# Edge-vote stage of the GNN mask: one-hot building moved from GpSimd to VectorE, and the winner merge widened to two lanes

A Trainium2 kernel in raw Bass, reviewed for correctness before it was run.

## The reference

~~~python
import numpy as np
import jax
import jax.numpy as jnp
def _softmax(x, axis=-1):
    return jax.nn.softmax(x, axis=axis)
def _gelu(x):
    return jax.nn.gelu(x, approximate=True)
def _silu(x):
    return jax.nn.silu(x)
def _sigmoid(x):
    return jax.nn.sigmoid(x)
def _layernorm(x, axis=-1, eps=1e-05):
    m = jnp.mean(x, axis=axis, keepdims=True)
    v = jnp.var(x, axis=axis, keepdims=True)
    return (x - m) / jnp.sqrt(v + eps)
def _scatter_add(tgt, idx, src, axis=0):
    return tgt.at[idx].add(src)
def _segment_sum(src, seg, n):
    return jax.ops.segment_sum(src, seg, n)
kernel_name = 'mk_gnn_ffn_d1_gnn_r32_be9f9b'
def setup_inputs(seed: int=0):
    np.random.seed(seed)
    _w = jnp.asarray
    def _rec_inputs():
        import jax
        import jax.numpy as jnp
        _gk = jax.random.key(seed)
        x = -0.0005963 + 1.001 * jax.random.normal(jax.random.fold_in(_gk, 1), (96, 1024), jnp.float32)
        src = jax.random.randint(jax.random.fold_in(_gk, 2), (3072,), 0, 96, jnp.int32)
        dst = jax.random.randint(jax.random.fold_in(_gk, 3), (3072,), 0, 96, jnp.int32)
        _o = jnp.argsort(dst, stable=True)
        src = src[_o]
        dst = dst[_o]
        edge_type_5 = jax.random.randint(jax.random.fold_in(_gk, 12), (3072,), 0, 5, jnp.int32)
        return (x, src, dst, edge_type_5)
    x, src, dst, edge_type_5 = _rec_inputs()
    def _L0_gnn_setup():
        import jax, jax.numpy as jnp
        import numpy as np
        N = 96
        E = 3072
        IN_F = 1024
        OUT_F = 1024
        H = 16
        D = OUT_F // H
        NUM_ETYPES = 4
        def _build_mask(edge_index, edge_type, edge_type_weights, dtype):
            src, dst = (edge_index[0], edge_index[1])
            w = jax.nn.softplus(edge_type_weights)
            mask = jnp.full((N, N), -jnp.inf, dtype=dtype)
            mask = mask.at[src, dst].set(w[edge_type - 1])
            diag = jnp.diagonal(mask)
            idx = jnp.arange(N)
            mask = mask.at[idx, idx].set(jnp.where(jnp.isneginf(diag), w[3], diag))
            return mask
        key = jax.random.key(seed)
        ks = jax.random.split(key, 20)
        p = lambda k, shape: jax.random.normal(k, shape, dtype=jnp.float32) * 0.02
        return {'x': jax.random.normal(ks[0], (N, IN_F), dtype=jnp.float32), 'edge_index': jax.random.randint(ks[1], (2, E), 0, N), 'edge_type': jax.random.randint(ks[2], (E,), 1, NUM_ETYPES + 1), 'edge_type_weights': jnp.ones((NUM_ETYPES,), jnp.float32) + 0.1 * jax.random.normal(ks[3], (NUM_ETYPES,), dtype=jnp.float32), 'wq': p(ks[4], (OUT_F, IN_F)), 'bq': p(ks[5], (OUT_F,)), 'wk': p(ks[6], (OUT_F, IN_F)), 'bk': p(ks[7], (OUT_F,)), 'wv': p(ks[8], (OUT_F, IN_F)), 'bv': p(ks[9], (OUT_F,)), 'wiq': p(ks[10], (OUT_F, OUT_F)), 'biq': p(ks[11], (OUT_F,)), 'wik': p(ks[12], (OUT_F, OUT_F)), 'bik': p(ks[13], (OUT_F,)), 'wiv': p(ks[14], (OUT_F, OUT_F)), 'biv': p(ks[15], (OUT_F,)), 'wo': p(ks[16], (OUT_F, OUT_F)), 'bo': p(ks[17], (OUT_F,))}
    _L0_gnn_all = _L0_gnn_setup()
    _L0_gnn_in = {k: v for k, v in _L0_gnn_all.items() if k in ('edge_type_weights', 'wq', 'bq', 'wk', 'bk', 'wv', 'bv', 'wiq', 'biq', 'wik', 'bik', 'wiv', 'biv', 'wo', 'bo')}
    del _L0_gnn_all
    def _L0_ffn_setup():
        import jax, jax.numpy as jnp
        import numpy as np
        B, S, D_IN, D_OUT = (16, 128, 1024, 1024)
        ACT_BITS = 8
        QB = float(2 ** (ACT_BITS - 1) - 1)
        key = jax.random.key(seed)
        k1, k2, k3 = jax.random.split(key, 3)
        x = jax.random.normal(k1, (B, S, D_IN), dtype=jnp.float32)
        ternary_weight = jax.random.randint(k2, (D_OUT, D_IN), 0, 3, dtype=jnp.int32)
        bias = jax.random.normal(k3, (D_OUT,), dtype=jnp.float32)
        act_scale = (jnp.max(jnp.abs(x)) / QB).astype(jnp.float32)
        return {'x': x, 'ternary_weight': ternary_weight, 'bias': bias, 'act_scale': act_scale}
    _L0_ffn_all = _L0_ffn_setup()
    _L0_ffn_in = {k: v for k, v in _L0_ffn_all.items() if k in ('ternary_weight', 'bias', 'act_scale')}
    del _L0_ffn_all
    return {'x': x, 'src': src, 'dst': dst, 'edge_type_5': edge_type_5, 'L0_gnn_edge_type_weights': _L0_gnn_in['edge_type_weights'], 'L0_gnn_wq': _L0_gnn_in['wq'], 'L0_gnn_bq': _L0_gnn_in['bq'], 'L0_gnn_wk': _L0_gnn_in['wk'], 'L0_gnn_bk': _L0_gnn_in['bk'], 'L0_gnn_wv': _L0_gnn_in['wv'], 'L0_gnn_bv': _L0_gnn_in['bv'], 'L0_gnn_wiq': _L0_gnn_in['wiq'], 'L0_gnn_biq': _L0_gnn_in['biq'], 'L0_gnn_wik': _L0_gnn_in['wik'], 'L0_gnn_bik': _L0_gnn_in['bik'], 'L0_gnn_wiv': _L0_gnn_in['wiv'], 'L0_gnn_biv': _L0_gnn_in['biv'], 'L0_gnn_wo': _L0_gnn_in['wo'], 'L0_gnn_bo': _L0_gnn_in['bo'], 'L0_ffn_ternary_weight': _L0_ffn_in['ternary_weight'], 'L0_ffn_bias': _L0_ffn_in['bias'], 'L0_ffn_act_scale': _L0_ffn_in['act_scale']}
def reference(x, src, dst, edge_type_5, L0_gnn_edge_type_weights, L0_gnn_wq, L0_gnn_bq, L0_gnn_wk, L0_gnn_bk, L0_gnn_wv, L0_gnn_bv, L0_gnn_wiq, L0_gnn_biq, L0_gnn_wik, L0_gnn_bik, L0_gnn_wiv, L0_gnn_biv, L0_gnn_wo, L0_gnn_bo, L0_ffn_ternary_weight, L0_ffn_bias, L0_ffn_act_scale):
    import jax
    import jax.numpy as jnp
    def _L0_gnn_ref(x, edge_index, edge_type, edge_type_weights, wq, bq, wk, bk, wv, bv, wiq, biq, wik, bik, wiv, biv, wo, bo):
        import jax, jax.numpy as jnp
        import numpy as np
        N = 96
        E = 3072
        IN_F = 1024
        OUT_F = 1024
        H = 16
        D = OUT_F // H
        NUM_ETYPES = 4
        def _build_mask(edge_index, edge_type, edge_type_weights, dtype):
            src, dst = (edge_index[0], edge_index[1])
            w = jax.nn.softplus(edge_type_weights)
            mask = jnp.full((N, N), -jnp.inf, dtype=dtype)
            mask = mask.at[src, dst].set(w[edge_type - 1])
            diag = jnp.diagonal(mask)
            idx = jnp.arange(N)
            mask = mask.at[idx, idx].set(jnp.where(jnp.isneginf(diag), w[3], diag))
            return mask
        q = x @ wq.T + bq
        k = x @ wk.T + bk
        v = x @ wv.T + bv
        q2 = (q @ wiq.T + biq).reshape(N, H, D).transpose(1, 0, 2)
        k2 = (k @ wik.T + bik).reshape(N, H, D).transpose(1, 0, 2)
        v2 = (v @ wiv.T + biv).reshape(N, H, D).transpose(1, 0, 2)
        mask = _build_mask(edge_index, edge_type, edge_type_weights, x.dtype)
        scale = 1.0 / np.sqrt(D).astype(np.float32)
        scores = jnp.einsum('hnd,hmd->hnm', q2, k2) * scale + mask[None]
        attn = jax.nn.softmax(scores, axis=-1)
        out = jnp.einsum('hnm,hmd->hnd', attn, v2)
        out = out.transpose(1, 0, 2).reshape(N, OUT_F)
        return out @ wo.T + bo
    def _L0_ffn_ref(x, ternary_weight, bias, act_scale):
        import jax, jax.numpy as jnp
        import numpy as np
        B, S, D_IN, D_OUT = (16, 128, 1024, 1024)
        ACT_BITS = 8
        QB = float(2 ** (ACT_BITS - 1) - 1)
        scale = jnp.maximum(act_scale, 1e-05)
        x_int = jnp.clip(jnp.round(x / scale), -QB, QB)
        x_dq = jnp.nan_to_num(x_int * scale, nan=0.0, posinf=10000.0, neginf=-10000.0)
        w = ternary_weight.astype(jnp.float32) - 1.0
        return jnp.einsum('bsi,oi->bso', x_dq, w) + bias
    edge_index = jnp.stack([src, dst])
    x = x + _L0_gnn_ref(_layernorm(x, axis=-1), edge_index, edge_type_5, L0_gnn_edge_type_weights, L0_gnn_wq, L0_gnn_bq, L0_gnn_wk, L0_gnn_bk, L0_gnn_wv, L0_gnn_bv, L0_gnn_wiq, L0_gnn_biq, L0_gnn_wik, L0_gnn_bik, L0_gnn_wiv, L0_gnn_biv, L0_gnn_wo, L0_gnn_bo)
    x = x + _L0_ffn_ref(_layernorm(x, axis=-1)[None], L0_ffn_ternary_weight, L0_ffn_bias, L0_ffn_act_scale)[0]
    return x
_drawn_inputs = setup_inputs
def setup_inputs(seed=0):
    import zlib
    import numpy as np
    out = dict(_drawn_inputs(seed))
    spreads = {}
    factors = {'L0_gnn_edge_type_weights': 15.208,
     'L0_gnn_wq': 4.145,
     'L0_gnn_bq': 8.0,
     'L0_gnn_wk': 4.135,
     'L0_gnn_bk': 64.0,
     'L0_gnn_bv': 4.247,
     'L0_gnn_wiq': 4.161,
     'L0_gnn_biq': 8.0,
     'L0_gnn_wik': 4.166,
     'L0_gnn_bik': 64.0,
     'L0_gnn_biv': 3.364}
    for name, (base, spread) in spreads.items():
        noise = np.random.default_rng([zlib.crc32(name.encode()), seed]).standard_normal(out[name].shape)
        drawn = base * np.exp(spread * noise) if base else spread * noise
        out[name] = jnp.asarray(drawn.astype(out[name].dtype))
    for name, factor in factors.items():
        out[name] = (out[name] * factor).astype(out[name].dtype)
    return out
~~~

## The kernel before

This version passed the check below.

~~~python
from contextlib import ExitStack
import concourse.bass as bass
from concourse import mybir
ALU = mybir.AluOpType
ACT = mybir.ActivationFunctionType
AX = mybir.AxisListType
F32 = mybir.dt.float32
BF16 = mybir.dt.bfloat16
I32 = mybir.dt.int32
U32 = mybir.dt.uint32
P = 128
N = 96
F = 1024
T = F // P
H = 16
D = F // H
E = 3072
EG = 64
NG = E // EG
HG = 4
LN_EPS = 1e-5
SCALE = 1.0 / 8.0
QB = 127.0
ROUND = 1.5 * 2.0 ** 23
NO_EDGE = -3.0e38
BIAS = 0
ETW = 8 * T
ACTS = ETW + 4
SMALL = ACTS + 1
IDENT = 0
IOTA = IDENT + P
RANK = IOTA + N
DIAG = RANK + 1
CONST = DIAG + N
def gnn_ffn(nc, x_t, small, const, edges, w_proj, w_ternary, out):
    ctx = ExitStack()
    with ctx:
        def sb(name, shape, dt=F32):
            return ctx.enter_context(nc.sbuf_tensor(name, shape, dt))
        def bank(name):
            return ctx.enter_context(nc.psum_tensor(name, [P, 512], F32))
        def sem(name):
            return ctx.enter_context(nc.semaphore(name))
        slot_a = sb("slot_a", [P, T, F])
        slot_b = sb("slot_b", [P, T, F])
        slot_c = sb("slot_c", [P, T, F])
        slot_d = sb("slot_d", [P, T, F])
        small_sb = sb("small_sb", [P, SMALL])
        const_sb = sb("const_sb", [P, CONST])
        edges_sb = sb("edges_sb", [EG, 3 * NG], I32)
        ones = sb("ones", [P, P])
        eps = sb("eps", [P, 1])
        x = sb("x", [P, T, N])
        xc = sb("xc", [P, T, N])
        sq = sb("sq", [P, T, N])
        tsum = sb("tsum", [P, N])
        ssum = sb("ssum", [P, N])
        std = sb("std", [P, N])
        rstd = sb("rstd", [P, N])
        xn = sb("xn", [P, T, N])
        qkv = sb("qkv", [P, 3 * T, N])
        q2 = sb("q2", [P, T, N])
        k2 = sb("k2", [P, T, N])
        v2t = sb("v2t", [P, T, N])
        v2 = sb("v2", [N, F])
        att = sb("att", [N, H, N])
        att_t = sb("att_t", [N, H, N])
        outt = sb("outt", [P, T, N])
        x1 = sb("x1", [P, T, N])
        x1b = sb("x1b", [P, T, N])
        xi = sb("xi", [P, T, N], BF16)
        xgood = sb("xgood", [P, T, N], BF16)
        fin = sb("fin", [P, T, N])
        smax = sb("smax", [N, H])
        ssm = sb("ssm", [N, H])
        rsm = sb("rsm", [N, H])
        edges_f = sb("edges_f", [EG, 3 * NG])
        typ3 = sb("typ3", [EG, NG])
        lvl = sb("lvl", [EG, NG])
        vote_w = sb("vote_w", [EG, NG])
        edge_tab = sb("edge_tab", [EG, NG, 3])
        edge_now = sb("edge_now", [EG, 2, 2, 3])
        src_hot = sb("src_hot", [EG, 2, 2, N], BF16)
        dst_hot = sb("dst_hot", [EG, 2, 2, N], BF16)
        blank = sb("blank", [N, 2, N])
        winner = sb("winner", [N, N])
        code = sb("code", [N, N], U32)
        sixth = sb("sixth", [N, N])
        typ = sb("typ", [N, N])
        is_typ = sb("is_typ", [N, 4, N], U32)
        mask = sb("mask", [N, N])
        wsp = sb("wsp", [N, 5, 4])
        scl = sb("scl", [P, 6])
        proj_ps = [bank("proj_ps0"), bank("proj_ps1")]
        mid = [bank(f"mid{i}") for i in range(4)]
        end = [bank("end0"), bank("end1")]
        vote_ps = mid[0:2]
        score_ps = mid
        stat_ps = end[0]
        s_x = sem("s_x")
        s_small = sem("s_small")
        s_const = sem("s_const")
        s_edges = sem("s_edges")
        landed_a = [sem(f"landed_a{j}") for j in range(T)]
        landed_b = [sem(f"landed_b{j}") for j in range(T)]
        landed_c = [sem(f"landed_c{j}") for j in range(T)]
        landed_d = [sem(f"landed_d{j}") for j in range(T)]
        proj_done = sem("proj_done")
        proj_free = sem("proj_free")
        edge_step = sem("edge_step")
        hot_ready = sem("hot_ready")
        votes_done = sem("votes_done")
        votes_free = sem("votes_free")
        pool_step = sem("pool_step")
        dve_step = sem("dve_step")
        act_step = sem("act_step")
        s_tsum = sem("s_tsum")
        s_mean = sem("s_mean")
        s_xc = sem("s_xc")
        s_sq = sem("s_sq")
        s_ssum = sem("s_ssum")
        s_var = sem("s_var")
        s_std = sem("s_std")
        s_xn = sem("s_xn")
        s_etw = sem("s_etw")
        s_scores = sem("s_scores")
        s_shift = sem("s_shift")
        s_exp = sem("s_exp")
        s_att = sem("s_att")
        s_attT = sem("s_attT")
        s_attT_sb = sem("s_attT_sb")
        s_v2 = sem("s_v2")
        s_v2_sb = sem("s_v2_sb")
        s_pv = sem("s_pv")
        s_pv_sb = sem("s_pv_sb")
        s_x1 = sem("s_x1")
        s_tern = sem("s_tern")
        s_xi = sem("s_xi")
        s_ffn = sem("s_ffn")
        s_fin = sem("s_fin")
        s_out = sem("s_out")
        ident = const_sb[:, IDENT:IDENT + P]
        iota = const_sb[0:EG, IOTA:IOTA + N]
        w_bf = slot_c[:, 0:T // 2, :].rearrange("p a b -> p (a b)").bitcast(BF16).rearrange(
            "p (o c) -> p o c", o=T)
        def head(h):
            par, u = h % 2, h // 2
            g = 2 * par + u // HG
            return par, u, g, u % HG, g * HG + u % HG
        block = ctx.enter_context(nc.Block())
        @block.sync
        def _(sp):
            for j in range(T):
                sp.dma_start(slot_a[:, j, :], w_proj[0, j]).then_inc(landed_a[j], 16)
            with sp.Fori(1, 3) as s:
                for j in range(T):
                    sp.wait_ge(proj_done, s * T + (j + 1 - T))
                    sp.dma_start(slot_a[:, j, :], w_proj[bass.ds(s, 1), j].rearrange("a p c -> p (a c)")).then_inc(landed_a[j], 16)
            for j in range(T):
                sp.dma_start(slot_b[:, j, :], w_proj[3, j]).then_inc(landed_b[j], 16)
            for j in range(T):
                sp.dma_start(slot_c[:, j, :], w_proj[4, j]).then_inc(landed_c[j], 16)
            for j in range(T):
                sp.dma_start(slot_d[:, j, :], w_proj[5, j]).then_inc(landed_d[j], 16)
            for j in range(T):
                sp.wait_ge(proj_done, 3 * T + j + 1)
                sp.dma_start(slot_b[:, j, :], w_proj[6, j]).then_inc(landed_b[j], 16)
            for j in range(T):
                sp.wait_ge(proj_done, 2 * T + j + 1)
                sp.dma_start(slot_a[:, j, :].bitcast(I32), w_ternary[j]).then_inc(landed_a[j], 16)
            for o in range(T):
                sp.wait_ge(s_fin, o + 1)
                sp.dma_start(out[:, o, :], fin[:, o, :]).then_inc(s_out, 16)
            sp.wait_ge(s_out, 16 * T)
        @block.gpsimd
        def _(pool):
            n = 0
            pool.wait_ge(s_edges, 16)
            nc.gpsimd.tensor_copy(edges_f[:], edges_sb[:]).then_inc(pool_step, 1)
            etype = edges_f[:, 2 * NG:3 * NG]
            pool.wait_ge(pool_step, 1)
            nc.gpsimd.tensor_scalar(typ3[:], etype, 4.0, None, ALU.is_equal).then_inc(pool_step, 1)
            nc.gpsimd.tensor_scalar(lvl[:], etype, 0.0, 2.5, ALU.is_equal, ALU.mult).then_inc(pool_step, 1)
            pool.wait_ge(pool_step, 3)
            nc.gpsimd.tensor_tensor(lvl[:], lvl[:], typ3[:], ALU.add).then_inc(pool_step, 1)
            pool.wait_ge(pool_step, 4)
            nc.gpsimd.tensor_scalar(typ3[:], typ3[:], -0.5, 0.5, ALU.mult, ALU.add).then_inc(pool_step, 1)
            nc.gpsimd.tensor_scalar(vote_w[:], etype, 0.5, 0.0, ALU.mult, ALU.add).then_inc(pool_step, 1)
            pool.wait_ge(pool_step, 6)
            nc.gpsimd.tensor_tensor(lvl[:], lvl[:], typ3[:], ALU.add).then_inc(pool_step, 1)
            pool.wait_ge(pool_step, 7)
            nc.gpsimd.tensor_tensor(lvl[:], lvl[:], vote_w[:], ALU.add).then_inc(pool_step, 1)
            pool.wait_ge(pool_step, 8)
            pool.wait_ge(s_const, 16)
            nc.gpsimd.tensor_scalar(vote_w[:], lvl[:], const_sb[0:EG, RANK:RANK + 1], 1.0, ALU.mult, ALU.mult).then_inc(pool_step, 1)
            pool.wait_ge(pool_step, 9)
            nc.gpsimd.tensor_copy(edge_tab[:, :, 0], edges_f[:, 0:NG]).then_inc(pool_step, 1)
            nc.gpsimd.tensor_copy(edge_tab[:, :, 1], vote_w[:]).then_inc(pool_step, 1)
            nc.gpsimd.tensor_copy(edge_tab[:, :, 2], edges_f[:, NG:2 * NG]).then_inc(pool_step, 1)
            pool.wait_ge(pool_step, 12)
            with pool.Fori(0, 3) as s:
                for j in range(T):
                    pool.wait_ge(votes_done, s * T + (j + 1))
                    nc.gpsimd.tensor_copy(edge_now[:, j % 2, :, :], edge_tab[:, bass.ds(s * (2 * T) + 2 * j, 2), :]).then_inc(edge_step, 1)
                    pool.wait_ge(edge_step, s * T + (j + 1))
                    pool.nop(nofuse=True)
                    for g in range(2):
                        nc.gpsimd.tensor_scalar(src_hot[:, j % 2, g, :], iota, edge_now[:, j % 2, g, 0:1],
                                                edge_now[:, j % 2, g, 1:2], ALU.is_equal, ALU.mult)
                        last = nc.gpsimd.tensor_scalar(dst_hot[:, j % 2, g, :], iota,
                                                       edge_now[:, j % 2, g, 2:3], 1.0,
                                                       ALU.is_equal, ALU.mult)
                    last.then_inc(hot_ready, 1)
            pool.wait_ge(s_x1, T)
            nc.gpsimd.tensor_tensor(x1b[:], x1[:], small_sb[:, BIAS + 7 * T:BIAS + 8 * T].unsqueeze(2).to_broadcast([P, T, N]),
                                    ALU.add).then_inc(pool_step, 1)
        @block.scalar
        def _(act):
            act.dma_start(x[:], x_t).then_inc(s_x, 16)
            act.dma_start(edges_sb[:], edges).then_inc(s_edges, 16)
            act.dma_start(const_sb[:], const).then_inc(s_const, 16)
            act.dma_start(small_sb[:], small).then_inc(s_small, 16)
            def layernorm(n):
                act.wait_ge(s_xc, n + 1)
                nc.scalar.activation(sq[:], xc[:], ACT.Square).then_inc(s_sq, 1)
                act.wait_ge(s_var, n + 1)
                nc.scalar.activation(std[:], stat_ps[:, N:2 * N], ACT.Sqrt, bias=eps[:, 0:1]).then_inc(s_std, 1)
            layernorm(0)
            act.sem_inc(proj_free, 2)
            act.wait_ge(s_small, 16)
            act.wait_ge(s_etw, 1)
            nc.scalar.activation(wsp[:, 1, :], wsp[:, 0, :], ACT.Exp, scale=-1.0).then_inc(act_step, 1)
            act.wait_ge(act_step, 1)
            nc.scalar.activation(wsp[:, 2, :], wsp[:, 1, :], ACT.Ln, bias=1.0).then_inc(act_step, 1)
            with act.Fori(0, 3) as s:
                for j in range(T):
                    act.wait_ge(proj_done, s * T + (j + 1))
                    nc.scalar.activation(qkv[:, bass.ds(s * T + j, 1), :].rearrange("p a n -> p (a n)"),
                                         proj_ps[j % 2][:, 0:N], ACT.Identity,
                                         bias=small_sb[:, bass.ds(s * T + (BIAS + j), 1)]).then_inc(proj_free, 1)
            def evacuate(s, dst):
                for j in range(T):
                    act.wait_ge(proj_done, s * T + j + 1)
                    nc.scalar.activation(dst[:, j, :], proj_ps[j % 2][:, 0:N], ACT.Identity,
                                         bias=small_sb[:, BIAS + s * T + j:BIAS + s * T + j + 1]).then_inc(proj_free, 1)
            evacuate(3, q2)
            evacuate(4, k2)
            for g in range(4):
                act.wait_ge(s_shift, g + 1)
                nc.scalar.activation(att[:, g * HG:(g + 1) * HG, :], att[:, g * HG:(g + 1) * HG, :],
                                     ACT.Exp).then_inc(s_exp, 1)
            evacuate(5, v2t)
            layernorm(1)
        @block.tensor
        def _(pe):
            def tile(s, j, weights, moving, k0=0):
                for k in range(T):
                    mm = nc.tensor.matmul(proj_ps[j % 2][:, 0:N], weights[:, j, k * P:(k + 1) * P],
                                          moving[:, k0 + k, :], start=(k == 0), stop=(k == T - 1))
                mm.then_inc(proj_done, 1)
            def node_sums(n):
                pe.wait_ge(s_tsum, n + 1)
                nc.tensor.matmul(stat_ps[:, 0:N], ones[:], tsum[:], start=True, stop=True).then_inc(s_mean, 1)
                pe.wait_ge(s_ssum, n + 1)
                nc.tensor.matmul(stat_ps[:, N:2 * N], ones[:], ssum[:], start=True, stop=True).then_inc(s_var, 1)
            node_sums(0)
            pe.sem_inc(votes_done, 2)
            pe.wait_ge(s_xn, 1)
            with pe.Fori(0, 3) as s:
                for j in range(T):
                    pe.wait_ge(landed_a[j], s * 16 + 16)
                    pe.wait_ge(proj_free, s * T + (j + 1))
                    tile(s, j, slot_a, xn)
                    pe.wait_ge(hot_ready, s * T + (j + 1))
                    pe.wait_ge(votes_free, s * T + (j + 1))
                    for g in range(2):
                        mm = nc.tensor.matmul(vote_ps[j % 2][0:N, g * N:(g + 1) * N], src_hot[:, j % 2, g, :],
                                              dst_hot[:, j % 2, g, :], start=True, stop=True)
                    mm.then_inc(votes_done, 1)
            def stage(s, weights, landed, times, moving, k0):
                for j in range(T):
                    pe.wait_ge(landed[j], 16 * times)
                    pe.wait_ge(proj_free, s * T + j + 1)
                    tile(s, j, weights, moving, k0)
            pe.wait_ge(proj_free, 3 * T + 2)
            stage(3, slot_b, landed_b, 1, qkv, 0)
            stage(4, slot_c, landed_c, 1, qkv, T)
            pe.wait_ge(proj_free, 5 * T + 2)
            for h in range(H):
                par, u, g, i, _ = head(h)
                if h == 0:
                    pe.wait_ge(votes_free, 3 * T + 2)
                rows = slice(D * par, D * par + D)
                mm = nc.tensor.matmul(score_ps[g][0:N, i * N:(i + 1) * N], q2[rows, u, :], k2[rows, u, :],
                                      start=True, stop=True)
            mm.then_inc(s_scores, 1)
            stage(5, slot_d, landed_d, 1, qkv, 2 * T)
            pe.wait_ge(proj_free, 6 * T + 2)
            for u in range(T):
                mm = nc.tensor.transpose(end[u // 4][0:N, (u % 4) * P:(u % 4 + 1) * P], v2t[:, u, :], ident)
                if u % 4 == 3:
                    mm.then_inc(s_v2, 1)
            for g in range(4):
                pe.wait_ge(s_att, g + 1)
                for i in range(HG):
                    mm = nc.tensor.transpose(score_ps[g][0:N, i * N:(i + 1) * N], att[:, g * HG + i, :],
                                             ident[0:N, 0:N])
                mm.then_inc(s_attT, 1)
            pe.wait_ge(s_attT_sb, 4)
            pe.wait_ge(s_v2_sb, 2)
            for h in range(H):
                par, u, g, i, a = head(h)
                mm = nc.tensor.matmul(end[u // 4][D * par:D * par + D, (u % 4) * N:(u % 4 + 1) * N],
                                      v2[:, h * D:(h + 1) * D], att_t[:, a, :], start=True, stop=True)
            mm.then_inc(s_pv, 1)
            pe.wait_ge(s_pv_sb, 2)
            stage(6, slot_b, landed_b, 2, outt, 0)
            node_sums(1)
            pe.wait_ge(s_xi, 1)
            for o in range(T):
                pe.wait_ge(s_tern, o + 1)
                if o >= 4:
                    pe.wait_ge(s_fin, o - 3)
                if o < 4:
                    bk = mid[o]
                else:
                    bk = mid[o % 4]
                for k in range(T):
                    mm = nc.tensor.matmul(bk[:, 0:N], w_bf[:, o, k * P:(k + 1) * P], xi[:, k, :],
                                          start=(k == 0), stop=(k == T - 1))
                mm.then_inc(s_ffn, 1)
        @block.vector
        def _(dve):
            steps = [0]
            def step(ins):
                steps[0] += 1
                ins.then_inc(dve_step, 1)
                dve.wait_ge(dve_step, steps[0])
            def bcast(a):
                return a.unsqueeze(1).to_broadcast([P, T, N])
            def layernorm_stats(n, src):
                nc.vector.tensor_reduce(tsum[:], src[:].rearrange("p t n -> p n t"), AX.X, ALU.add).then_inc(s_tsum, 1)
                dve.wait_ge(s_mean, n + 1)
                nc.vector.tensor_tensor(xc[:], src[:], bcast(stat_ps[:, 0:N]), ALU.subtract).then_inc(s_xc, 1)
                dve.wait_ge(s_sq, n + 1)
                nc.vector.tensor_reduce(ssum[:], sq[:].rearrange("p t n -> p n t"), AX.X, ALU.add).then_inc(s_ssum, 1)
                dve.wait_ge(s_std, n + 1)
                step(nc.vector.reciprocal(rstd[:], std[:]))
            nc.vector.memset(eps[:], LN_EPS)
            step(nc.vector.memset(ones[:], 1.0 / F))
            dve.wait_ge(s_x, 16)
            layernorm_stats(0, x)
            nc.vector.tensor_tensor(xn[:], xc[:], bcast(rstd[:]), ALU.mult).then_inc(s_xn, 1)
            dve.wait_ge(s_small, 16)
            step(nc.vector.tensor_scalar(wsp[:, 3, :], small_sb[0:N, ETW:ETW + 4], 0.0, None, ALU.max))
            nc.vector.scalar_tensor_tensor(out=wsp[:, 0, :], in0=wsp[:, 3, :], scalar=2.0,
                                           in1=small_sb[0:N, ETW:ETW + 4], op0=ALU.mult,
                                           op1=ALU.subtract).then_inc(s_etw, 1)
            step(nc.vector.tensor_scalar(scl[:, 0:1], small_sb[:, ACTS:ACTS + 1], 1e-5, None, ALU.max))
            step(nc.vector.reciprocal(scl[:, 1:2], scl[:, 0:1]))
            dve.wait_ge(s_const, 16)
            step(nc.vector.tensor_copy(winner[:], const_sb[0:N, DIAG:DIAG + N]))
            dve.sem_inc(votes_free, 2)
            base = steps[0]
            with dve.Fori(0, 3) as s:
                for j in range(T):
                    dve.wait_ge(votes_done, s * T + (j + 3))
                    nc.vector.tensor_scalar(blank[:], vote_ps[j % 2][0:N, 0:2 * N].rearrange(
                        "p (g n) -> p g n", g=2), 0.0, None, ALU.is_equal).then_inc(dve_step, 1)
                    for g in range(2):
                        at = base + 4 * j + 2 * g + 1
                        dve.wait_ge(dve_step, s * (4 * T) + at)
                        nc.vector.tensor_tensor(winner[:], winner[:], blank[:, g, :], ALU.mult).then_inc(dve_step, 1)
                        dve.wait_ge(dve_step, s * (4 * T) + (at + 1))
                        last = nc.vector.tensor_tensor(winner[:], winner[:], vote_ps[j % 2][0:N, g * N:(g + 1) * N], ALU.add)
                        if g == 0:
                            last.then_inc(dve_step, 1)
                    last.then_inc(votes_free, 1)
                    dve.wait_ge(votes_free, s * T + (j + 3))
            steps[0] += 4 * T * 3
            step(nc.vector.tensor_scalar(code[:], winner[:].bitcast(U32), 22, None, ALU.logical_shift_right))
            step(nc.vector.tensor_scalar(sixth[:], code[:], 63.5, 1.0 / 6.0, ALU.subtract, ALU.mult))
            step(nc.vector.tensor_scalar(sixth[:], sixth[:], ROUND, ROUND, ALU.add, ALU.subtract))
            step(nc.vector.scalar_tensor_tensor(out=typ[:], in0=sixth[:], scalar=-6.0, in1=code[:],
                                                op0=ALU.mult, op1=ALU.add))
            nc.vector.memset(mask[:], NO_EDGE)
            dve.wait_ge(act_step, 2)
            step(nc.vector.tensor_tensor(wsp[:, 4, :], wsp[:, 2, :], wsp[:, 3, :], ALU.add))
            for t in range(4):
                last = nc.vector.tensor_scalar(is_typ[:, t, :], typ[:], 62.0 + t, None, ALU.is_equal)
            step(last)
            for t in range(4):
                step(nc.vector.copy_predicated(mask[:], is_typ[:, t, :], wsp[:, 4, t:t + 1].to_broadcast([N, N])))
            dve.wait_ge(s_scores, 1)
            for g in range(4):
                heads = slice(g * HG, (g + 1) * HG)
                a = att[:, heads, :]
                step(nc.vector.scalar_tensor_tensor(
                    out=a, in0=score_ps[g][0:N, 0:HG * N].rearrange("p (h n) -> p h n", h=HG), scalar=SCALE,
                    in1=mask[:].unsqueeze(1).to_broadcast([N, HG, N]), op0=ALU.mult, op1=ALU.add))
                step(nc.vector.tensor_reduce(smax[:, heads], a, AX.X, ALU.max))
                nc.vector.tensor_tensor(a, a, smax[:, heads].unsqueeze(2).to_broadcast([N, HG, N]),
                                        ALU.subtract).then_inc(s_shift, 1)
            for g in range(4):
                heads = slice(g * HG, (g + 1) * HG)
                a = att[:, heads, :]
                dve.wait_ge(s_exp, g + 1)
                step(nc.vector.tensor_reduce(ssm[:, heads], a, AX.X, ALU.add))
                step(nc.vector.reciprocal(rsm[:, heads], ssm[:, heads]))
                nc.vector.tensor_tensor(a, a, rsm[:, heads].unsqueeze(2).to_broadcast([N, HG, N]),
                                        ALU.mult).then_inc(s_att, 1)
            for b in range(2):
                dve.wait_ge(s_v2, b + 1)
                nc.vector.tensor_copy(v2[:, b * 512:(b + 1) * 512], end[b][0:N, :]).then_inc(s_v2_sb, 1)
            for g in range(4):
                dve.wait_ge(s_attT, g + 1)
                nc.vector.tensor_copy(att_t[:, g * HG:(g + 1) * HG, :],
                                      score_ps[g][0:N, 0:HG * N].rearrange("p (h n) -> p h n", h=HG)).then_inc(s_attT_sb, 1)
            dve.wait_ge(s_pv, 1)
            for b in range(2):
                nc.vector.tensor_copy(outt[:, b * 4:(b + 1) * 4, :],
                                      end[b][:, 0:4 * N].rearrange("p (u n) -> p u n", u=4)).then_inc(s_pv_sb, 1)
            for j in range(T):
                dve.wait_ge(proj_done, 6 * T + j + 1)
                nc.vector.scalar_tensor_tensor(out=x1[:, j, :], in0=proj_ps[j % 2][:, 0:N],
                                               scalar=small_sb[:, BIAS + 6 * T + j:BIAS + 6 * T + j + 1],
                                               in1=x[:, j, :], op0=ALU.add, op1=ALU.add).then_inc(proj_free, 1)
                dve.wait_ge(proj_free, 6 * T + j + 3)
            dve.sem_inc(s_x1, T)
            layernorm_stats(1, x1)
            step(nc.vector.tensor_scalar(rstd[:], rstd[:], scl[:, 1:2], None, ALU.mult))
            step(nc.vector.tensor_tensor(xc[:], xc[:], bcast(rstd[:]), ALU.mult))
            nc.vector.tensor_tensor(xgood[:], xc[:], xc[:], ALU.is_equal)
            step(nc.vector.tensor_scalar(sq[:], xc[:], QB, -QB, ALU.min, ALU.max))
            step(nc.vector.tensor_scalar(xi[:], sq[:], ROUND, ROUND, ALU.add, ALU.subtract))
            nc.vector.tensor_tensor(xi[:], xi[:], xgood[:], ALU.mult).then_inc(s_xi, 1)
            for j in range(T):
                dve.wait_ge(landed_a[j], 64)
                nc.vector.tensor_scalar(w_bf[:, j, :], slot_a[:, j, :].bitcast(I32), -1.0, None, ALU.add).then_inc(s_tern, 1)
            for o in range(T):
                dve.wait_ge(s_ffn, o + 1)
                if o == 0:
                    dve.wait_ge(pool_step, 13)
                nc.vector.scalar_tensor_tensor(out=fin[:, o, :], in0=mid[o % 4][:, 0:N], scalar=scl[:, 0:1],
                                               in1=x1b[:, o, :], op0=ALU.mult, op1=ALU.add).then_inc(s_fin, 1)
def kernel(x, src, dst, edge_type_5, L0_gnn_edge_type_weights, L0_gnn_wq, L0_gnn_bq, L0_gnn_wk, L0_gnn_bk,
           L0_gnn_wv, L0_gnn_bv, L0_gnn_wiq, L0_gnn_biq, L0_gnn_wik, L0_gnn_bik, L0_gnn_wiv, L0_gnn_biv,
           L0_gnn_wo, L0_gnn_bo, L0_ffn_ternary_weight, L0_ffn_bias, L0_ffn_act_scale):
    import numpy as np
    import concourse.bacc as bacc
    from concourse.bass_utils import run_bass_kernel_spmd
    def chunks(w):
        return np.asarray(w).reshape(T, P, T, P).transpose(0, 3, 2, 1).reshape(T, P, F)
    small = np.empty((P, SMALL), np.float32)
    for i, b in enumerate((L0_gnn_bq, L0_gnn_bk, L0_gnn_bv, L0_gnn_biq, L0_gnn_bik, L0_gnn_biv, L0_gnn_bo,
                           L0_ffn_bias)):
        small[:, BIAS + i * T:BIAS + (i + 1) * T] = np.asarray(b).reshape(T, P).T
    small[:, ETW:ETW + 4] = np.asarray(L0_gnn_edge_type_weights)[None, :]
    small[:, ACTS] = np.asarray(L0_ffn_act_scale)
    const = np.zeros((P, CONST), np.float32)
    const[:, IDENT:IDENT + P] = np.eye(P)
    const[:, IOTA:IOTA + N] = np.arange(N)[None, :]
    const[:, RANK] = 2.0 ** (3.0 * (np.arange(P) % EG) - 96.0)
    const[:N, DIAG:DIAG + N] = np.eye(N) * 3.0 * 2.0 ** -96
    arrays = {
        "in_x_t": np.ascontiguousarray(np.asarray(x).reshape(N, T, P).transpose(2, 1, 0)),
        "in_small": small,
        "in_const": const,
        "in_edges": np.ascontiguousarray(np.concatenate(
            [np.asarray(a).reshape(NG, EG).T for a in (src, dst, edge_type_5)], axis=1)),
        "in_w_proj": np.stack([chunks(w) for w in (L0_gnn_wq, L0_gnn_wk, L0_gnn_wv, L0_gnn_wiq, L0_gnn_wik,
                                                   L0_gnn_wiv, L0_gnn_wo)]),
        "in_w_ternary": np.ascontiguousarray(chunks(L0_ffn_ternary_weight)),
    }
    nc = bacc.Bacc("TRN2", target_bir_lowering=False, num_devices=1)
    aps = [nc.dram_tensor(name, a.shape, mybir.dt.from_np(a.dtype), kind="ExternalInput").ap()
           for name, a in arrays.items()]
    out = nc.dram_tensor("out", (P, T, N), F32, kind="ExternalOutput").ap()
    gnn_ffn(nc, *aps, out)
    r = run_bass_kernel_spmd(nc, [arrays], core_ids=[0])
    return r.results[0]["out"].reshape(P, T, N).transpose(2, 1, 0).reshape(N, F)
~~~

## The change

The change shortens the loop that turns the edge list into a per-pair edge type. GpSimd now only copies the three per-edge columns of the current trip into `edge_now`. VectorE builds the bf16 one-hot operands from a bf16 `iota`. The 48 edge groups are split into an early and a late half, one group from each per trip, and each half keeps its own lane of `winner`, so one multiply and one add merge both groups. After the loop, a predicated copy lets the late lane override the early one, which keeps the last-write-wins rule.

~~~diff
--- before.py
+++ after.py
@@ -77,14 +77,15 @@
         edges_f = sb("edges_f", [EG, 3 * NG])
         typ3 = sb("typ3", [EG, NG])
         lvl = sb("lvl", [EG, NG])
         vote_w = sb("vote_w", [EG, NG])
-        edge_tab = sb("edge_tab", [EG, NG, 3])
+        edge_tab = sb("edge_tab", [EG, 2, NG // 2, 3])
         edge_now = sb("edge_now", [EG, 2, 2, 3])
         src_hot = sb("src_hot", [EG, 2, 2, N], BF16)
         dst_hot = sb("dst_hot", [EG, 2, 2, N], BF16)
         blank = sb("blank", [N, 2, N])
-        winner = sb("winner", [N, N])
+        winner = sb("winner", [N, 2, N])
+        iota = sb("iota", [EG, N], BF16)
         code = sb("code", [N, N], U32)
         sixth = sb("sixth", [N, N])
         typ = sb("typ", [N, N])
         is_typ = sb("is_typ", [N, 4, N], U32)
@@ -139,9 +140,8 @@
         s_ffn = sem("s_ffn")
         s_fin = sem("s_fin")
         s_out = sem("s_out")
         ident = const_sb[:, IDENT:IDENT + P]
-        iota = const_sb[0:EG, IOTA:IOTA + N]
         w_bf = slot_c[:, 0:T // 2, :].rearrange("p a b -> p (a b)").bitcast(BF16).rearrange(
             "p (o c) -> p o c", o=T)
         def head(h):
             par, u = h % 2, h // 2
@@ -193,25 +193,15 @@
             pool.wait_ge(pool_step, 8)
             pool.wait_ge(s_const, 16)
             nc.gpsimd.tensor_scalar(vote_w[:], lvl[:], const_sb[0:EG, RANK:RANK + 1], 1.0, ALU.mult, ALU.mult).then_inc(pool_step, 1)
             pool.wait_ge(pool_step, 9)
-            nc.gpsimd.tensor_copy(edge_tab[:, :, 0], edges_f[:, 0:NG]).then_inc(pool_step, 1)
-            nc.gpsimd.tensor_copy(edge_tab[:, :, 1], vote_w[:]).then_inc(pool_step, 1)
-            nc.gpsimd.tensor_copy(edge_tab[:, :, 2], edges_f[:, NG:2 * NG]).then_inc(pool_step, 1)
+            for col, part in ((0, edges_f[:, 0:NG]), (1, vote_w[:]), (2, edges_f[:, NG:2 * NG])):
+                nc.gpsimd.tensor_copy(edge_tab[:, :, :, col], part.rearrange("p (a g) -> p a g", a=2)).then_inc(pool_step, 1)
             pool.wait_ge(pool_step, 12)
             with pool.Fori(0, 3) as s:
                 for j in range(T):
                     pool.wait_ge(votes_done, s * T + (j + 1))
-                    nc.gpsimd.tensor_copy(edge_now[:, j % 2, :, :], edge_tab[:, bass.ds(s * (2 * T) + 2 * j, 2), :]).then_inc(edge_step, 1)
-                    pool.wait_ge(edge_step, s * T + (j + 1))
-                    pool.nop(nofuse=True)
-                    for g in range(2):
-                        nc.gpsimd.tensor_scalar(src_hot[:, j % 2, g, :], iota, edge_now[:, j % 2, g, 0:1],
-                                                edge_now[:, j % 2, g, 1:2], ALU.is_equal, ALU.mult)
-                        last = nc.gpsimd.tensor_scalar(dst_hot[:, j % 2, g, :], iota,
-                                                       edge_now[:, j % 2, g, 2:3], 1.0,
-                                                       ALU.is_equal, ALU.mult)
-                    last.then_inc(hot_ready, 1)
+                    nc.gpsimd.tensor_copy(edge_now[:, j % 2, :, :], edge_tab[:, :, bass.ds(s * T + j, 1), :].rearrange("p a g c -> p a (g c)")).then_inc(edge_step, 1)
             pool.wait_ge(s_x1, T)
             nc.gpsimd.tensor_tensor(x1b[:], x1[:], small_sb[:, BIAS + 7 * T:BIAS + 8 * T].unsqueeze(2).to_broadcast([P, T, N]),
                                     ALU.add).then_inc(pool_step, 1)
         @block.scalar
@@ -358,28 +348,33 @@
                                            op1=ALU.subtract).then_inc(s_etw, 1)
             step(nc.vector.tensor_scalar(scl[:, 0:1], small_sb[:, ACTS:ACTS + 1], 1e-5, None, ALU.max))
             step(nc.vector.reciprocal(scl[:, 1:2], scl[:, 0:1]))
             dve.wait_ge(s_const, 16)
-            step(nc.vector.tensor_copy(winner[:], const_sb[0:N, DIAG:DIAG + N]))
+            nc.vector.tensor_copy(iota[:], const_sb[0:EG, IOTA:IOTA + N])
+            nc.vector.tensor_copy(winner[:, 0, :], const_sb[0:N, DIAG:DIAG + N])
+            step(nc.vector.memset(winner[:, 1, :], 0.0))
             dve.sem_inc(votes_free, 2)
             base = steps[0]
             with dve.Fori(0, 3) as s:
                 for j in range(T):
+                    dve.wait_ge(edge_step, s * T + (j + 1))
+                    for g in range(2):
+                        nc.vector.tensor_scalar(src_hot[:, j % 2, g, :], iota[:], edge_now[:, j % 2, g, 0:1],
+                                                edge_now[:, j % 2, g, 1:2], ALU.is_equal, ALU.mult)
+                        last = nc.vector.tensor_scalar(dst_hot[:, j % 2, g, :], iota[:], edge_now[:, j % 2, g, 2:3],
+                                                       1.0, ALU.is_equal, ALU.mult)
+                    last.then_inc(hot_ready, 1)
                     dve.wait_ge(votes_done, s * T + (j + 3))
-                    nc.vector.tensor_scalar(blank[:], vote_ps[j % 2][0:N, 0:2 * N].rearrange(
-                        "p (g n) -> p g n", g=2), 0.0, None, ALU.is_equal).then_inc(dve_step, 1)
-                    for g in range(2):
-                        at = base + 4 * j + 2 * g + 1
-                        dve.wait_ge(dve_step, s * (4 * T) + at)
-                        nc.vector.tensor_tensor(winner[:], winner[:], blank[:, g, :], ALU.mult).then_inc(dve_step, 1)
-                        dve.wait_ge(dve_step, s * (4 * T) + (at + 1))
-                        last = nc.vector.tensor_tensor(winner[:], winner[:], vote_ps[j % 2][0:N, g * N:(g + 1) * N], ALU.add)
-                        if g == 0:
-                            last.then_inc(dve_step, 1)
-                    last.then_inc(votes_free, 1)
+                    new = vote_ps[j % 2][0:N, 0:2 * N].rearrange("p (g n) -> p g n", g=2)
+                    nc.vector.tensor_scalar(blank[:], new, 0.0, None, ALU.is_equal).then_inc(dve_step, 1)
+                    dve.wait_ge(dve_step, s * (2 * T) + (base + 2 * j + 1))
+                    nc.vector.tensor_tensor(winner[:], winner[:], blank[:], ALU.mult).then_inc(dve_step, 1)
+                    dve.wait_ge(dve_step, s * (2 * T) + (base + 2 * j + 2))
+                    nc.vector.tensor_tensor(winner[:], winner[:], new, ALU.add).then_inc(votes_free, 1)
                     dve.wait_ge(votes_free, s * T + (j + 3))
-            steps[0] += 4 * T * 3
-            step(nc.vector.tensor_scalar(code[:], winner[:].bitcast(U32), 22, None, ALU.logical_shift_right))
+            steps[0] += 2 * T * 3
+            step(nc.vector.copy_predicated(winner[:, 0, :], winner[:, 1, :].bitcast(U32), winner[:, 1, :]))
+            step(nc.vector.tensor_scalar(code[:], winner[:, 0, :].bitcast(U32), 22, None, ALU.logical_shift_right))
             step(nc.vector.tensor_scalar(sixth[:], code[:], 63.5, 1.0 / 6.0, ALU.subtract, ALU.mult))
             step(nc.vector.tensor_scalar(sixth[:], sixth[:], ROUND, ROUND, ALU.add, ALU.subtract))
             step(nc.vector.scalar_tensor_tensor(out=typ[:], in0=sixth[:], scalar=-6.0, in1=code[:],
                                                 op0=ALU.mult, op1=ALU.add))
~~~

## The check

The check is the build for the chip, then a run in the instruction-level simulator with its race detector on. The run must end, and the outputs must be finite and agree with the reference within bounds. The ways it can end:

A. it passes
B. a data race: two accesses to the same memory (SBUF, PSUM or DRAM) that nothing orders, a PSUM bank conflict among them
C. a semaphore race: a wait that different increments can meet, or an increment or clear that is not ordered with a wait and can change what the wait sees
D. deadlock or hang: instructions wait on each other for ever, whether the build finds the cycle, the simulator stops, or the run times out
E. NaN or inf turns up in an output or on the way
F. wrong values: finite, but they differ from the reference by more than the check allows
G. a read of memory that was never written or still holds another tile's data, or an access out of bounds
H. the build refuses the kernel: no space, an operand or instruction that the hardware rules do not allow, or a check of the builder such as low-precision accumulation
I. the chip stops the program with an error

## The review, before the run

Write t = s*T + j for the global trip, 0 to 23.

**`edge_now` (GpSimd writes, VectorE reads).** This is a new cross-engine hand-over and deserves the least trust, because the old self-wait and `pool.nop(nofuse=True)` are gone.
- Read after write: the copy carries `.then_inc(edge_step, 1)` and VectorE opens each trip with `dve.wait_ge(edge_step, s * T + (j + 1))`. Only GpSimd increments `edge_step`, once per trip.
- Write after read: GpSimd waits `votes_done >= t+1`. PE preloads 2, so this means the votes of trip t-2 are complete. Those matmuls waited `hot_ready >= t-1`, which VectorE raises on its last one-hot of trip t-2. The chain VectorE, PE, GpSimd therefore closes. When GpSimd runs one trip ahead, it writes the other parity.
- The one-hot instructions read `edge_now` as pointer scalars behind a real semaphore wait.

**`src_hot`, `dst_hot`.** VectorE rewrites parity t%2 after trip t-1 waited `votes_done >= t+2`, so every earlier vote matmul has finished. PE waits `hot_ready >= t+1`. The increment sits on the last of four in-order instructions, the same idiom as the four `is_typ` writes under one `step(last)`.

**Vote banks.** PE waits `votes_free >= t+1` after a preload of 2, so VectorE's add of trip t-2 is done. That add is the bank's last reader. Neighbouring trips use different banks, `mid[0]` and `mid[1]`. The scores wait for `3 * T + 2` = 26 = 2 + 24.

**`dve_step`.** Each trip now adds 2: `blank` and the multiply. The waits are base + 2t + 1 and base + 2t + 2. `s * (2 * T)` is 16 per outer trip, and `steps[0] += 2 * T * 3` adds 48. The add is awaited through `votes_free >= t+3`, so the next trip's merge and the final `copy_predicated` see a settled `winner`.

**`pool_step`.** The three-column loop still takes it from 9 to 12, and `x1b` makes 13, which VectorE awaits.

**Deadlock.** Trip 0 needs `votes_done >= 1`, given by PE after `node_sums(0)`, and VectorE's loop comes after its first layernorm. Later trips depend only on earlier ones. ACT's `s_etw` is raised before VectorE's loop. No cycle found.

**Shapes and bounds.** `edge_tab` is [64, 2, 24, 3]. `bass.ds(s * T + j, 1)` reaches 23. Merging the size-1 group dimension with 3 columns gives [64, 2, 3], matching the destination. `new`, `blank` and `winner` are all [96, 2, 96]. Every operand starts at partition 0, and the add takes one PSUM input.

**Initialisation.** Lane 0 is the diagonal seed and lane 1 is memset to 0. `iota`, both lanes and the memset are covered by the `step` on the memset, issued last on the same engine.

**Space.** SBUF per partition is about 206,100 bytes against roughly 212,900 usable. The change adds 576.

**Numerics.**
- `iota` values 0 to 95 are exact in bf16.
- Vote levels 1, 1.5, 2 and 3 times a power of two are exact. Lower ranks add at most 3/7 of a rank's unit, so no level crosses the next.
- `code` is 62 + 6r plus 0, 1, 2 or 3 for the levels 1, 1.5, 2 and 3, decoded as before. An empty cell gives code 0 and type 66, which matches none.

**Order.** Lane 0 holds groups 0 to 23 and lane 1 holds groups 24 to 47. Any nonzero late vote must win, diagonal included, and the predicated copy does that. An unvoted lane-1 cell stays exactly 0 (0·1+0), and any voted one has nonzero bits under `bitcast(U32)`. The remaining doubt is that this mask holds float bit patterns rather than 0/1. A nonzero test handles that; a test of the low bit would not.

Chances: A 89%, B 3%, C 1%, D 1%, E 0.5%, F 2.5%, G 0.5%, H 2%, I 0.5%.

Forecast: A

## The result

The version passed the check.

## Which parts matter

Each of these was run through the same check:

- the change without its part at lines 197 to 199 (from `nc.gpsimd.tensor_copy(edge_tab[:, :, 0], edges_f[:, 0:NG]).then_inc(po`) of the kernel before: was refused by the build ("AssertionError: tensor_copy free size mismatch: AP[0] has 6 elements per partition, AP[1] has 48 elements per partition /   line 475, in kernel: gnn_ffn(nc, *aps, out) /   line 175, in gnn_ffn: @block.gpsimd")
- the change without its part at lines 204 to 213 (from `nc.gpsimd.tensor_copy(edge_now[:, j % 2, :, :], edge_tab[:, bass.ds(s `) of the kernel before: was refused by the build ("IndexError: For AP AP { tensor: Py(0x7f334832a3e0), offset: Int(0), ap: BoxedI64Pairs([[144, 64], [72, 2], [3, 24], [1, 3]]), const_val: None, runtime_checks: RuntimeChecks(None), dep_tracking_offset: None }, index DynSlice(start=RuntimeValue(val=BinaryOp(left=RuntimeValue(val=RegisterHandles(handles=(RegisterHandle(name="Pool_Pool___fori_228_i_snap_231", engine=Pool),)), min_val=0, max_val=2, guaranteed_mod_val=0, out_of_modulus=1), right=RuntimeValue(val=16, min_val=16, max_val=16, guaranteed_mod_val=0, out_of_modulus=16), op=mult), min_val=0, max_val=")
- the change without its part at lines 362 to 381 (from `step(nc.vector.tensor_copy(winner[:], const_sb[0:N, DIAG:DIAG + N]))`) of the kernel before: was refused by the build ("AssertionError: tensor_copy free size mismatch: AP[0] has 192 elements per partition, AP[1] has 96 elements per partition /   line 469, in kernel: gnn_ffn(nc, *aps, out) /   line 322, in gnn_ffn: @block.vector")

## Why

Write t = s*T + j for the trip, 0 to 23.

**`edge_now` hand-over.** GpSimd's copy ends in `.then_inc(edge_step, 1)`. VectorE starts its trip with `dve.wait_ge(edge_step, s * T + (j + 1))`, so copy t has landed before its columns are read as scalars.

For reuse, GpSimd waits for `votes_done` to reach t+1. PE preloads 2, so the votes of t-1 trips are finished, the last from trip t-2. PE issued those only after `hot_ready` reached t-1, which VectorE raises on its last one-hot of trip t-2. The old reader of that parity is therefore finished. A wait one lower in VectorE would have let it read the parity before the copy, which is a race (not run).

**`src_hot` and `dst_hot`.** In trip t-1 VectorE waits `votes_done` at t+2, which is 2 plus one for each of trips 0 to t-1. Rewriting parity t%2 in trip t is thus safe from the matmuls of trip t-2. PE waits `hot_ready` at t+1 before it reads.

**Vote banks.** PE waits `votes_free` at t+1. With the preload of 2, this covers the adds of trips 0 to t-2, and the add is the last reader of its bank.

**Counters.** `dve_step` falls from four to two increments a trip. All three places follow: the stride `s * (2 * T)`, the waits at base + 2t + 1 and base + 2t + 2, and `steps[0] += 2 * T * 3`. Had the stride stayed at `4 * T`, the first wait of the second outer trip would ask for base + 33. Only base + 17 would have been raised, and VectorE would wait for ever (not run).

**Edge order.** `edge_tab` splits the 48 groups as `"p (a g) -> p a g", a=2`, so lane 0 takes groups 0 to 23 and lane 1 takes groups 24 to 47. The final `copy_predicated` lets lane 1 override lane 0, diagonal seed included. If neighbouring groups had still been paired, a vote of group 1 in lane 1 would beat a later vote for the same pair from group 2 in lane 0, giving a wrong edge type there (not run). `dst` is sorted in these inputs, so repeats of a pair lie close together and cross a boundary between neighbouring groups.

**Lane 1 start.** `step(nc.vector.memset(winner[:, 1, :], 0.0))` makes the first multiply defined. It also keeps an unvoted cell at exact zero bits, so the predicate leaves lane 0 alone there. Without it, never-written memory would be read (not run).

**The predicate.** The mask is `winner[:, 1, :].bitcast(U32)`, which holds float bit patterns. A vote of exactly 1 times a power of two has a zero low bit. The pass fits a nonzero test in the simulator.

**Precision.** Node numbers 0 to 95 and the levels 1, 1.5, 2 and 3 times a power of two are exact in bf16. Lower ranks add at most 3/7 of a rank's unit, which is less than the smallest gap of 0.5.

**What the partial runs settle.** All three were refused by the build. The old `edge_tab` copies met 6 elements against 48. The old `edge_now` copy put a runtime slice on a dimension that is now 2 long. The old `winner` set-up copy met 192 against 96, and the old merge after it was not reached. They show that these old parts do not fit the new shapes of `edge_tab` and `winner`. They say nothing about any semaphore or about the merge order. Those rest on the counts above and on the passing run with the race detector on.

## On a chip

Whether the chip's predicated copy also treats any nonzero 32-bit pattern as true is not settled by the simulator, and nothing shown states it. The order of the new cross-engine accesses rests on semaphores in the code, not on simulator timing. `hot_ready` is attached to the last of a trip's four one-hot instructions, so the first three also rely on VectorE finishing its instructions in order.

## The review in hindsight

The forecast was right. The step that decided it was counting both directions of the `edge_now` hand-over with real values: the wait on `edge_step` for the read, and the chain from `votes_done` back through `hot_ready` for the reuse. Checking that stride, waits and `steps[0]` all moved to two increments a trip closed the hang. Checking that lane 1 holds the later groups closed the ordering question.

One step was loose. "Later trips depend only on earlier ones" is not literally true. Within a trip, VectorE's merge waits for PE's votes of that same trip. What makes it safe is code order: VectorE raises `hot_ready` before it reaches the `votes_done` wait. PE also waits on `landed_a` and `proj_free` before the votes, and the deadlock paragraph did not follow those. For PE's trip t, ACT's loop and SP's weight loads wait on `proj_done` of earlier trips only, so the conclusion stands.

The doubt about a mask of float bits was the right one to leave open, and the passing run answers it for the simulator.

## What to carry to other kernels

When work moves from one engine to another, recount each shared buffer in both directions: the new reader's wait on the writer, and the writer's wait before it reuses the slot. When the number of increments per trip changes, check the loop stride, the waits inside the trip and the total carried past the loop together. When a sequential merge is split into lanes, check that the split keeps the order that the final combine assumes. A partial version that the build refuses over shapes shows that the old part does not fit the new shapes, and leaves the synchronisation to be argued from the code.
